# Embedding lookup, pairwise field products and a three-layer MLP

A Trainium2 kernel in raw Bass, and a series of changes to it. Each change is traced through the code, then its result is given.

The batch of 2048 runs as eight super-batches of 256 rows, with 32 field slots of width 64 per row. The 14 smallest tables are split into three bf16 parts and looked up on PE as one-hot products that DVE sums into `rows`; Pool gathers the other slots (and slots 12 and 13 in super-batch 0) with indirect DMAs driven by `index`. PE transposes `rows` group by group, ACT (and DVE in the last super-batch) drains the result to `emb_t`, and PE forms the Gram products that ACT and DVE fold. SP (with Pool in the last super-batch) rearranges the folded products into `pairs` and adds the dense inputs, and PE, ACT and DVE run the three layers. `rows`, `index`, `folded` and `pairs` are double-buffered by parity, and explicit semaphores order every hand-over.

## The inputs

The reference program's inputs, by name, type and shape:

~~~text
dense_ctx: float32 [2048, 16]
ids: int32 [2048, 32]
tbl_0: float32 [12500, 64]
tbl_1: float32 [12500, 64]
tbl_2: float32 [12500, 64]
tbl_3: float32 [1250, 64]
tbl_4: float32 [12500, 64]
tbl_5: float32 [12500, 64]
tbl_6: float32 [12500, 64]
tbl_7: float32 [125000, 64]
tbl_8: float32 [12500, 64]
tbl_9: float32 [1250, 64]
tbl_10: float32 [1000, 64]
tbl_11: float32 [1000, 64]
tbl_12: float32 [1250, 64]
tbl_13: float32 [1000, 64]
tbl_14: float32 [1250, 64]
tbl_15: float32 [1250, 64]
tbl_16: float32 [1250, 64]
tbl_17: float32 [12500, 64]
tbl_18: float32 [1000, 64]
tbl_19: float32 [12500, 64]
tbl_20: float32 [12500, 64]
tbl_21: float32 [125000, 64]
tbl_22: float32 [1000, 64]
tbl_23: float32 [1250, 64]
tbl_24: float32 [1000, 64]
tbl_25: float32 [1250, 64]
tbl_26: float32 [1000, 64]
tbl_27: float32 [1000, 64]
tbl_28: float32 [12500, 64]
tbl_29: float32 [12500, 64]
tbl_30: float32 [1000, 64]
tbl_31: float32 [12500, 64]
W_top1: float32 [512, 512]
b_top1: float32 [512]
W_top2: float32 [512, 256]
b_top2: float32 [256]
W_top3: float32 [256, 1]
~~~

## The kernel

This version passes the check below.

~~~python
from contextlib import ExitStack
import numpy as np
import concourse.bass as bass
from concourse import mybir
BATCH, FIELDS, DIM, DENSE = 2048, 32, 64, 16
HIDDEN1, HIDDEN2 = 512, 256
P = 128
TILES = 2
SUPER = TILES * P
SUPERS = BATCH // SUPER
HALF = FIELDS // 2
QUAD = P // FIELDS
QUADS = SUPER // QUAD
WARM_FIRST, WARM_NEXT, WARM_LAST = 40, 10, 32
BATCH_Q = 8
GRAM_BATCHES = QUADS // BATCH_Q
GROUP_F = 4
GROUPS = FIELDS // GROUP_F
CHUNKS = HALF // QUAD
OT1, OT2 = HIDDEN1 // P, HIDDEN2 // P
VOCAB = [12500, 12500, 12500, 1250, 12500, 12500, 12500, 125000, 12500, 1250, 1000, 1000, 1250, 1000, 1250, 1250,
         1250, 12500, 1000, 12500, 12500, 125000, 1000, 1250, 1000, 1250, 1000, 1000, 12500, 12500, 1000, 12500]
LOOKED_UP = sorted(range(FIELDS), key=lambda f: (VOCAB[f], f))[:14]
GATHERED = [f for f in range(FIELDS) if f not in LOOKED_UP]
SLOT_FIELD = LOOKED_UP + GATHERED
UNITS = len(LOOKED_UP)
FIRST_UNITS = 12
GATHERED_FIRST = [sum(slot >= FIRST_UNITS for slot in range(g * GROUP_F, (g + 1) * GROUP_F)) for g in range(GROUPS)]
GATHERS_IN = [sum(slot >= UNITS for slot in range(g * GROUP_F, (g + 1) * GROUP_F)) for g in range(GROUPS)]
TP = 125
SPAN = [VOCAB[f] // TP for f in LOOKED_UP]
SPAN_MAX = max(SPAN)
assert max(VOCAB[f] for f in LOOKED_UP) < 2048
SPAN_AT = [sum(SPAN[:u]) for u in range(UNITS + 1)]
PARTS = 3
RING = 4
PIECES = [(0, 3), (3, 6), (6, 9), (9, UNITS)]
assert all(SPAN[a] == SPAN[b - 1] for a, b in PIECES)
PIECE_OF = [p for p, (a, b) in enumerate(PIECES) for _ in range(a, b)]
TURN_UNITS = [[]] + [[u] for u in range(GROUPS - 1)]
GRAM_UNITS = [[7, 8], [9, 10], [11, 12], [13]]
assert [u for units in TURN_UNITS + GRAM_UNITS for u in units] == list(range(UNITS))
GRAM_UNITS += [[]] * (GRAM_BATCHES - len(GRAM_UNITS))
READY_MADE = 3
assert READY_MADE < RING and READY_MADE <= PIECES[0][1] and not any(GRAM_UNITS[GRAM_BATCHES - READY_MADE + 1:])
CONVERT_BEFORE = range(GRAM_BATCHES - len(PIECES), GRAM_BATCHES)
assert not any(GRAM_UNITS[CONVERT_BEFORE[0] + 2:])
SP_MOVES = 10
PAUSE = 7
MOVES = [(i, jq) for i in range(QUAD) for jq in range(QUAD)]
LAYER1_BEFORE, LAYER2_BEFORE, LAYER3_BEFORE = (4, 5), 6, 7
EMPTY = 2 * GROUPS
GRAM_EMPTY = 2
Y_EMPTY = 2
def slot_meaning():
    pair = {}
    for a in range(FIELDS):
        for b in range(a + 1, FIELDS):
            pair[a, b] = len(pair)
    rows = np.zeros((P, CHUNKS), np.int64)
    second = np.zeros((FIELDS, HALF), np.int32)
    for n in range(FIELDS):
        for j in range(HALF):
            second[n, j] = j <= n if n < HALF else n - HALF < j
            other = HALF + j if second[n, j] else j
            if n == HALF + j:
                row = len(pair) + j
            else:
                row = pair[tuple(sorted((SLOT_FIELD[n], SLOT_FIELD[other])))]
            rows[(j // CHUNKS) * FIELDS + n, j % CHUNKS] = row
    assert sorted(rows.ravel()) == list(range(HIDDEN1))
    return rows, np.tile(second, (QUAD, QUAD))
def build(nc, ids, tables, dense, w1, b1, w2, b2, w3, identity, second, looked_ids, first_rows, out):
    fp32, i32, bf16, fp16 = mybir.dt.float32, mybir.dt.int32, mybir.dt.bfloat16, mybir.dt.float16
    ALU, ACT, AX = mybir.AluOpType, mybir.ActivationFunctionType, mybir.AxisListType
    ids_v = ids.rearrange("(s t p) f -> s p t f", t=TILES, p=P)
    ctx = ExitStack()
    with ctx:
        def sb(name, shape, dt):
            return ctx.enter_context(nc.sbuf_tensor(name, shape, dt))
        def ps(name, shape, dt):
            return ctx.enter_context(nc.psum_tensor(name, shape, dt))
        def sem(name):
            return ctx.enter_context(nc.semaphore(name))
        index = sb("index", [P, 2, TILES, FIELDS], i32)
        rows = sb("rows", [P, 2, FIELDS, TILES, DIM], fp32)
        emb_t = sb("emb_t", [P, P, FIELDS], fp32)
        folded = sb("folded", [P, 2, QUAD, HALF, QUADS], fp32)
        pairs = sb("pairs", [P, 2, QUAD, CHUNKS, QUADS], fp32)
        h1 = sb("h1", [P, OT1, SUPER], fp32)
        h2 = sb("h2", [P, OT2, SUPER], fp32)
        y = sb("y", [1, BATCH], fp32)
        w1_sb = sb("w1_sb", [P, CHUNKS, HIDDEN1], fp32)
        w2_sb = sb("w2_sb", [P, OT1, HIDDEN2], fp32)
        w3_sb = sb("w3_sb", [P, OT2], fp32)
        b1_sb = sb("b1_sb", [P, OT1], fp32)
        b2_sb = sb("b2_sb", [P, OT2], fp32)
        ident_sb = sb("ident_sb", [P, P], fp32)
        second_sb = sb("second_sb", [P, QUAD * HALF], i32)
        split_sb = sb("split_sb", [TP, SPAN_AT[-1], PARTS, DIM], bf16)
        first_sb = sb("first_sb", [TP, len(PIECES)], fp32)
        ids32 = sb("ids32", [TP, UNITS, SUPER], i32)
        place = sb("place", [TP, UNITS, SUPER], fp16)
        onehot = sb("onehot", [TP, RING, SPAN_MAX, SUPER], bf16)
        spare = [emb_t[0:TP].rearrange("p b f -> p (b f)"), folded[0:TP, 1].rearrange("p i j q -> p (i j q)"),
                 folded[0:TP, 0].rearrange("p i j q -> p (i j q)")]
        per_spare = (UNITS + 2) // 3
        whole = [spare[u // per_spare][:, (SPAN_AT[u] - SPAN_AT[u - u % per_spare]) * DIM:
                                       (SPAN_AT[u + 1] - SPAN_AT[u - u % per_spare]) * DIM] for u in range(UNITS)]
        residue = [h1[0:TP].rearrange("p o b -> p (o b)"), pairs[0:TP, 0].rearrange("p i j q -> p (i j q)")]
        turn_ps = ps("turn_ps", [P, 2, GROUP_F, P], fp32)
        gram_ps = ps("gram_ps", [P, 2, TILES, BATCH_Q // TILES, 2, QUAD * HALF], fp32)
        mlp_ps = ps("mlp_ps", [P, 2, 2, SUPER], fp32)
        turn_bank = [mlp_ps[:, h].rearrange("p a b -> p (a b)").rearrange("p (k b) -> p k b", k=GROUP_F)
                     for h in range(2)] + [turn_ps[:, 0], turn_ps[:, 1]]
        index_loaded = [sem("index_loaded_even"), sem("index_loaded_odd")]
        rows_landed = [[sem(f"rows_landed_{p}_{g}") for g in range(GROUPS)] for p in range(2)]
        weights_loaded = sem("weights_loaded")
        ident_loaded = sem("ident_loaded")
        second_loaded = sem("second_loaded")
        turned = sem("turned")
        turned_drained = sem("turned_drained")
        turned_by_dve = sem("turned_by_dve")
        gram_ready = sem("gram_ready")
        first_copied = sem("first_copied")
        second_copied = sem("second_copied")
        pairs_moved = sem("pairs_moved")
        moved_by_pool = sem("moved_by_pool")
        dense_placed = [sem("dense_placed_even"), sem("dense_placed_odd")]
        layer1_ready = sem("layer1_ready")
        h1_ready = sem("h1_ready")
        layer2_ready = sem("layer2_ready")
        h2_ready = sem("h2_ready")
        layer3_ready = sem("layer3_ready")
        y_ready = sem("y_ready")
        y_stored = sem("y_stored")
        whole_loaded = [sem(f"whole_loaded_{u}") for u in range(UNITS)]
        first_loaded = sem("first_loaded")
        ids32_first = [sem(f"ids32_first_{p}") for p in range(len(PIECES))]
        ids32_loaded = sem("ids32_loaded")
        ids_converted = sem("ids_converted")
        high_split = sem("high_split")
        high_taken = sem("high_taken")
        middle_split = sem("middle_split")
        table_split = sem("table_split")
        onehot_ready = sem("onehot_ready")
        lookup_ready = sem("lookup_ready")
        looked_up = sem("looked_up")
        gathers_begun = sem("gathers_begun")
        paused = sem("paused")
        folds_begun = sem("folds_begun")
        block = ctx.enter_context(nc.Block())
        ids_v = ids.rearrange("(s t p) f -> s p t f", t=TILES, p=P)
        WEIGHTS = 5
        def move_cells(engine, i, jq, parity):
            return engine.dma_start(pairs[FIELDS * jq:FIELDS * (jq + 1), parity, i],
                                    folded[FIELDS * i:FIELDS * (i + 1), parity, i, CHUNKS * jq:CHUNKS * (jq + 1), :])
        @block.sync
        def _(sp):
            sp.dma_start(index[:, 0], ids_v[0]).then_inc(index_loaded[0], 16)
            sp.dma_start(index[:, 1], ids_v[1]).then_inc(index_loaded[1], 16)
            sp.dma_start(first_sb[:], first_rows).then_inc(first_loaded, 16)
            sp.dma_start(ident_sb[:], identity).then_inc(ident_loaded, 16)
            for u, f in enumerate(LOOKED_UP):
                sp.dma_start(whole[u], tables[f].rearrange("(p c) d -> p (c d)", p=TP)).then_inc(whole_loaded[u], 16)
                if u < len(PIECES):
                    us = slice(*PIECES[u])
                    sp.dma_start(ids32[:, us], looked_ids[0:1, us].to_broadcast([TP, PIECES[u][1] - PIECES[u][0], SUPER])
                                 ).then_inc(ids32_first[u], 16)
            sp.dma_start(second_sb[:], second).then_inc(second_loaded, 16)
            for to, of in ((w1_sb, w1), (b1_sb, b1), (w2_sb, w2), (b2_sb, b2), (w3_sb, w3)):
                sp.dma_start(to[:], of).then_inc(weights_loaded, 16)
            def rearrange_pairs(s, parity, own=len(MOVES)):
                sp.wait_ge(second_copied, GRAM_EMPTY + GRAM_BATCHES * (s + 1))
                for i, jq in MOVES[:own]:
                    move_cells(sp, i, jq, parity).then_inc(pairs_moved, 16)
                sp.wait_ge(pairs_moved, 16 * (len(MOVES) * s + own))
                if own < len(MOVES):
                    sp.wait_ge(moved_by_pool, 16 * (len(MOVES) - own))
                for jj in range(CHUNKS):
                    sp.dma_start(pairs[HALF + jj:P:FIELDS + CHUNKS, parity, :, jj, :],
                                 dense[s].rearrange("(a b) (i q) -> b a i q", b=CHUNKS, i=QUAD)[jj]
                                 ).then_inc(dense_placed[parity], 16)
            def refill_index(s, parity):
                sp.wait_ge(turned, GROUPS * (s - 1))
                sp.dma_start(index[:, parity], ids_v[s]).then_inc(index_loaded[parity], 16)
            def refill_ids32(s):
                sp.wait_ge(ids_converted, len(PIECES) * s)
                sp.dma_start(ids32[:], looked_ids[bass.ds(s, 1)].to_broadcast([TP, UNITS, SUPER])
                             ).then_inc(ids32_loaded, 16)
            refill_ids32(1)
            with sp.Fori(0, SUPERS // 2 - 1) as pair:
                refill_index(2 * pair + 2, 0)
                refill_ids32(2 * pair + 2)
                rearrange_pairs(2 * pair, 0)
                refill_index(2 * pair + 3, 1)
                refill_ids32(2 * pair + 3)
                rearrange_pairs(2 * pair + 1, 1)
            refill_ids32(SUPERS)
            rearrange_pairs(SUPERS - 2, 0)
            rearrange_pairs(SUPERS - 1, 1, own=SP_MOVES)
            sp.wait_ge(y_ready, Y_EMPTY + SUPERS)
            sp.dma_start(out.rearrange("b o -> o b"), y[:]).then_inc(y_stored, 16)
            sp.wait_ge(y_stored, 16)
        @block.gpsimd
        def _(pool):
            def gather(s, parity, turn, begin=UNITS):
                pool.wait_ge(index_loaded[parity], 16 * (turn + 1))
                pool.wait_ge(turned_drained, EMPTY + GROUPS * (s - 1))
                pool.sem_inc(gathers_begun, 1)
                for slot in range(begin, FIELDS):
                    f = SLOT_FIELD[slot]
                    for t in range(TILES):
                        nc.gpsimd.indirect_dma_start(
                            rows[:, parity, slot, t, :], None, tables[f][:, :],
                            bass.IndirectOffsetOnAxis(index[:, parity, t, f:f + 1], 0),
                        ).then_inc(rows_landed[parity][slot // GROUP_F], 16)
                        for _ in range(PAUSE):
                            pool.sem_inc(paused, 1)
            gather(0, 0, 0, begin=FIRST_UNITS)
            gather(1, 1, 0)
            with pool.Fori(1, SUPERS // 2) as pair:
                gather(2 * pair, 0, pair)
                gather(2 * pair + 1, 1, pair)
            pool.wait_ge(second_copied, GRAM_EMPTY + GRAM_BATCHES * SUPERS)
            for i, jq in MOVES[SP_MOVES:]:
                move_cells(pool, i, jq, 1).then_inc(moved_by_pool, 16)
        @block.tensor
        def _(pe):
            def transpose_group(s, parity, turn, g, banks):
                if g == 0:
                    pe.wait_ge(looked_up, FIRST_UNITS + UNITS * s)
                if GATHERED_FIRST[g]:
                    more = (1 - parity) * (GATHERED_FIRST[g] - GATHERS_IN[g])
                    pe.wait_ge(rows_landed[parity][g], 16 * TILES * (GATHERS_IN[g] * (turn + 1) + more))
                if g == 1:
                    pe.wait_ge(y_ready, Y_EMPTY + s - 1)
                if g >= banks and banks == 2:
                    pe.wait_ge(turned_drained, EMPTY + GROUPS * s + g - 1)
                elif g >= banks:
                    if g % 2:
                        pe.wait_ge(turned_by_dve, (g - 1) // 2 - 1)
                    else:
                        pe.wait_ge(turned_drained, EMPTY + GROUPS * s + g // 2 - 1)
                for k in range(GROUP_F):
                    last = nc.tensor.transpose(turn_bank[g % banks][:, k, :],
                                               rows[:, parity, GROUP_F * g + k].rearrange("p t d -> p (t d)"), ident_sb[:])
                last.then_inc(turned, 1)
            def look_up(s, u, first=False):
                n = u if first else UNITS * s - (UNITS - FIRST_UNITS) + u
                if first or u >= FIRST_UNITS:
                    pe.wait_ge(table_split, u + 1)
                if u >= 2:
                    pe.wait_ge(looked_up, n - 1)
                pe.wait_ge(onehot_ready, n + 1)
                for t in range(TILES):
                    for c in range(SPAN[u]):
                        last = nc.tensor.matmul(
                            turn_ps[:, u % 2].rearrange("p k b -> p (k b)")[:, t * PARTS * DIM:(t + 1) * PARTS * DIM],
                            onehot[:, u % RING, c, P * t:P * (t + 1)],
                            split_sb[:, SPAN_AT[u] + c].rearrange("p a d -> p (a d)"),
                            start=(c == 0), stop=(c == SPAN[u] - 1))
                last.then_inc(lookup_ready, 1)
            def gram_batch(s, k):
                pe.wait_ge(second_copied, GRAM_EMPTY + GRAM_BATCHES * s + k - 1)
                for u in range(BATCH_Q):
                    quad = BATCH_Q * k + u
                    t, q = u % TILES, (BATCH_Q * k + u) // TILES
                    e = emb_t[DIM * t:DIM * (t + 1), QUAD * q:QUAD * (q + 1), :]
                    last = nc.tensor.matmul(gram_ps[:, k % 2, t, u // TILES].rearrange("p h ij -> p (h ij)"),
                                            e.rearrange("p b f -> p (b f)"),
                                            e.rearrange("p b (h j) -> p h b j", h=2),
                                            start=True, stop=True)
                last.then_inc(gram_ready, 1)
            def layer1_tile(s, o, parity, turn):
                if o == 0:
                    pe.wait_ge(dense_placed[parity], 16 * CHUNKS * (turn + 1))
                if o == OT1 // 2:
                    pe.wait_ge(y_ready, Y_EMPTY + s)
                for jj in range(CHUNKS):
                    last = nc.tensor.matmul(mlp_ps[:, o // 2, o % 2, :], w1_sb[:, jj, P * o:P * (o + 1)],
                                            pairs[:, parity, :, jj, :], start=(jj == 0), stop=(jj == CHUNKS - 1))
                if o % 2:
                    last.then_inc(layer1_ready, 1)
            def layer2(s):
                for o in range(OT2):
                    for k in range(OT1):
                        if o == 0 and k != 1:
                            pe.wait_ge(h1_ready, OT1 * s + max(k + 1, 2))
                        last = nc.tensor.matmul(mlp_ps[:, 0, o, :], w2_sb[:, k, P * o:P * (o + 1)], h1[:, k, :],
                                                start=(k == 0), stop=(k == OT1 - 1))
                last.then_inc(layer2_ready, 1)
            def layer3(s):
                for k in range(OT2):
                    pe.wait_ge(h2_ready, OT2 * s + k + 1)
                    last = nc.tensor.matmul(mlp_ps[0:1, 1, 0, :], w3_sb[:, k:k + 1], h2[:, k, :],
                                            start=(k == 0), stop=(k == OT2 - 1))
                last.then_inc(layer3_ready, 1)
            def stay_warm(products):
                for _ in range(products):
                    nc.tensor.transpose(gram_ps[:, 0, 0].rearrange("p u h ij -> p (u h ij)")[:, 0:P], ident_sb[:], ident_sb[:])
            def step(s, parity, turn, mlp=True, ahead=True):
                for g in range(GROUPS):
                    if ahead:
                        for u in TURN_UNITS[g]:
                            look_up(s + 1, u)
                    if not ahead and g == GROUPS - 1:
                        pe.wait_ge(second_copied, GRAM_EMPTY + GRAM_BATCHES * s)
                        stay_warm(WARM_LAST)
                    transpose_group(s, parity, turn, g, 2 if ahead else 4)
                if not ahead:
                    stay_warm(WARM_NEXT)
                for k in range(GRAM_BATCHES):
                    if ahead:
                        for u in GRAM_UNITS[k]:
                            look_up(s + 1, u)
                    if k == 0:
                        if ahead:
                            pe.wait_ge(turned_drained, EMPTY + GROUPS * (s + 1))
                        else:
                            pe.wait_ge(turned_drained, EMPTY + GROUPS * s + GROUPS // 2)
                            pe.wait_ge(turned_by_dve, GROUPS // 2)
                    if mlp and k in LAYER1_BEFORE:
                        for o in range(OT1 // 2):
                            layer1_tile(s - 1, OT1 // 2 * LAYER1_BEFORE.index(k) + o, 1 - parity, turn - 1 + parity)
                    if mlp and k == LAYER2_BEFORE:
                        layer2(s - 1)
                    if mlp and k == LAYER3_BEFORE:
                        layer3(s - 1)
                    gram_batch(s, k)
            pe.wait_ge(ident_loaded, 16)
            for u in range(FIRST_UNITS):
                stay_warm(WARM_FIRST if u == 0 else WARM_NEXT)
                look_up(0, u, first=True)
            step(0, 0, 0, mlp=False)
            pe.wait_ge(weights_loaded, 16 * WEIGHTS)
            with pe.Fori(0, SUPERS // 2 - 1) as pair:
                step(2 * pair + 1, 1, pair)
                step(2 * pair + 2, 0, pair + 1)
            step(SUPERS - 1, 1, SUPERS // 2 - 1, mlp=False, ahead=False)
            for s in (SUPERS - 2, SUPERS - 1):
                for o in range(OT1):
                    layer1_tile(s, o, s % 2, s // 2)
                layer2(s)
                layer3(s)
        def drain_turned(engine, copy, done, s, g, banks):
            engine.wait_ge(turned, GROUPS * s + g + 1)
            copy(emb_t[:, :, GROUP_F * g:GROUP_F * (g + 1)],
                 turn_bank[g % banks].rearrange("p f b -> p b f")).then_inc(done, 1)
        def part(u, which):
            return split_sb[:, SPAN_AT[u]:SPAN_AT[u + 1], which, :]
        def table_rows(u, flat):
            return flat[:, 0:SPAN[u] * DIM].rearrange("p (c d) -> p c d", d=DIM)
        @block.scalar
        def _(act):
            act.sem_inc(turned_drained, EMPTY)
            def layer1_half(s, half):
                act.wait_ge(layer1_ready, 2 * s + half + 1)
                for o in (2 * half, 2 * half + 1):
                    nc.scalar.activation(h1[:, o, :], mlp_ps[:, half, o % 2, :], ACT.Relu,
                                         bias=b1_sb[:, o:o + 1]).then_inc(h1_ready, 1)
            def convert(s, piece, first=False):
                if first:
                    act.wait_ge(ids32_first[piece], 16)
                elif piece == 0:
                    act.wait_ge(ids32_loaded, 16 * s)
                us = slice(*PIECES[piece])
                nc.scalar.activation(place[:, us, :], ids32[:, us, :], ACT.Identity,
                                     bias=first_sb[:, piece:piece + 1]).then_inc(ids_converted, 1)
            def layer2_drain(s):
                act.wait_ge(layer2_ready, s + 1)
                for o in range(OT2):
                    nc.scalar.activation(h2[:, o, :], mlp_ps[:, 0, o, :], ACT.Relu,
                                         bias=b2_sb[:, o:o + 1]).then_inc(h2_ready, 1)
            def step(s, parity, mlp=True, ahead=True):
                for g in range(0, GROUPS, 1 if ahead else 2):
                    drain_turned(act, nc.scalar.copy, turned_drained, s, g, 2 if ahead else 4)
                for k in range(GRAM_BATCHES):
                    if mlp and k in LAYER1_BEFORE:
                        layer1_half(s - 1, LAYER1_BEFORE.index(k))
                    if mlp and k == LAYER2_BEFORE:
                        layer2_drain(s - 1)
                    if ahead and k in CONVERT_BEFORE:
                        convert(s + 2, CONVERT_BEFORE.index(k))
                    act.wait_ge(gram_ready, GRAM_BATCHES * s + k + 1)
                    nc.scalar.copy(folded[:, parity, :, :, BATCH_Q * k:BATCH_Q * (k + 1)].rearrange("p i j (q t) -> p (i j) q t", t=TILES),
                                   gram_ps[:, k % 2, :, :, 0, :].rearrange("p t q ij -> p ij q t")).then_inc(first_copied, 1)
            def high(u):
                act.wait_ge(whole_loaded[u], 16)
                nc.scalar.copy(part(u, 0), table_rows(u, whole[u])).then_inc(high_split, 1)
            def middle(u):
                act.wait_ge(high_taken, u + 1)
                nc.scalar.copy(part(u, 1), table_rows(u, residue[u % 2])).then_inc(middle_split, 1)
            act.wait_ge(first_loaded, 16)
            convert(0, 0, first=True)
            high(0)
            high(1)
            for piece in range(1, len(PIECES)):
                convert(0, piece, first=True)
            for u in range(UNITS):
                middle(u)
                if u + 2 < UNITS:
                    high(u + 2)
            act.wait_ge(onehot_ready, FIRST_UNITS)
            for piece in range(len(PIECES)):
                convert(1, piece)
            step(0, 0, mlp=False)
            act.wait_ge(weights_loaded, 16 * WEIGHTS)
            with act.Fori(0, SUPERS // 2 - 1) as pair:
                step(2 * pair + 1, 1)
                step(2 * pair + 2, 0)
            step(SUPERS - 1, 1, mlp=False, ahead=False)
            for s in (SUPERS - 2, SUPERS - 1):
                layer1_half(s, 0)
                layer1_half(s, 1)
                layer2_drain(s)
        @block.vector
        def _(dve):
            dve.sem_inc(second_copied, GRAM_EMPTY)
            dve.sem_inc(y_ready, Y_EMPTY)
            def layer3_drain(s):
                dve.wait_ge(layer3_ready, s + 1)
                nc.vector.tensor_copy(y[:, bass.ds(s * SUPER, SUPER)].rearrange("o (t q i) -> o i q t", i=QUAD, t=TILES),
                                      mlp_ps[0:1, 1, 0, :].rearrange("o (i q t) -> o i q t", i=QUAD, t=TILES)).then_inc(y_ready, 1)
            def make_onehot(s, u):
                dve.wait_ge(ids_converted, len(PIECES) * s + PIECE_OF[u] + 1)
                for c in range(SPAN[u]):
                    last = nc.vector.tensor_scalar(onehot[:, u % RING, c, :], place[:, u, :],
                                                   float(c), None, ALU.is_equal)
                last.then_inc(onehot_ready, 1)
            def add_parts(s, u, parity, first=False):
                dve.wait_ge(lookup_ready, (u if first else UNITS * s - (UNITS - FIRST_UNITS) + u) + 1)
                nc.vector.reduce_sum(
                    rows[:, parity, u, :, :],
                    turn_ps[:, u % 2].rearrange("p k b -> p (k b)")[:, 0:TILES * PARTS * DIM]
                    .rearrange("p (t a d) -> p t d a", t=TILES, a=PARTS), AX.X).then_inc(looked_up, 1)
            def follow(s, units, parity):
                for u in units:
                    add_parts(s, u, parity)
                    if u + READY_MADE < UNITS:
                        make_onehot(s, u + READY_MADE)
            def step(s, parity, mlp=True, ahead=True):
                if not ahead:
                    for g in range(1, GROUPS, 2):
                        drain_turned(dve, nc.vector.tensor_copy, turned_by_dve, s, g, 4)
                if ahead:
                    for g in range(GROUPS):
                        follow(s + 1, TURN_UNITS[g], 1 - parity)
                for k in range(GRAM_BATCHES):
                    if ahead:
                        follow(s + 1, GRAM_UNITS[k], 1 - parity)
                        if k >= GRAM_BATCHES - READY_MADE:
                            make_onehot(s + 2, k - (GRAM_BATCHES - READY_MADE))
                    if mlp and k == LAYER3_BEFORE:
                        layer3_drain(s - 1)
                    dve.wait_ge(first_copied, GRAM_BATCHES * s + k + 1)
                    dve.sem_inc(folds_begun, 1)
                    nc.vector.copy_predicated(
                        folded[:, parity, :, :, BATCH_Q * k:BATCH_Q * (k + 1)].rearrange("p i j (q t) -> p (i j) q t", t=TILES),
                        second_sb[:].unsqueeze(2).unsqueeze(2).to_broadcast([P, QUAD * HALF, BATCH_Q // TILES, TILES]),
                        gram_ps[:, k % 2, :, :, 1, :].rearrange("p t q ij -> p ij q t")).then_inc(second_copied, 1)
            def take_high(u):
                if u >= 2:
                    dve.wait_ge(table_split, u - 1)
                dve.wait_ge(high_split, u + 1)
                nc.vector.tensor_tensor(table_rows(u, residue[u % 2]), table_rows(u, whole[u]), part(u, 0),
                                        ALU.subtract).then_inc(high_taken, 1)
            def low(u):
                dve.wait_ge(middle_split, u + 1)
                nc.vector.tensor_tensor(part(u, 2), table_rows(u, residue[u % 2]), part(u, 1),
                                        ALU.subtract).then_inc(table_split, 1)
            take_high(0)
            for u in range(UNITS):
                if RING <= u < FIRST_UNITS:
                    add_parts(0, u - RING, 0, first=True)
                if u < FIRST_UNITS:
                    make_onehot(0, u)
                if u + 1 < UNITS:
                    take_high(u + 1)
                low(u)
            for u in range(FIRST_UNITS - RING, FIRST_UNITS):
                add_parts(0, u, 0, first=True)
            for u in range(READY_MADE):
                make_onehot(1, u)
            dve.wait_ge(second_loaded, 16)
            step(0, 0, mlp=False)
            with dve.Fori(0, SUPERS // 2 - 1) as pair:
                step(2 * pair + 1, 1)
                step(2 * pair + 2, 0)
            step(SUPERS - 1, 1, mlp=False, ahead=False)
            layer3_drain(SUPERS - 2)
            layer3_drain(SUPERS - 1)
def kernel(**inputs):
    import concourse.bacc as bacc
    from concourse.bass_utils import run_bass_kernel_spmd
    nc = bacc.Bacc("TRN2", target_bir_lowering=False, num_devices=1)
    arrays = {}
    def given(name, a):
        a = np.ascontiguousarray(a)
        arrays[name] = a
        return nc.dram_tensor(name, a.shape, mybir.dt.from_np(a.dtype), kind="ExternalInput").ap()
    rows, second = slot_meaning()
    x = {k: np.asarray(v) for k, v in inputs.items()}
    ids = given("ids", x["ids"])
    tables = [given(f"tbl_{f}", x[f"tbl_{f}"]) for f in range(FIELDS)]
    dense = given("dense", x["dense_ctx"].reshape(SUPERS, TILES, P // QUAD, QUAD, DENSE).transpose(0, 4, 3, 2, 1)
                  .reshape(SUPERS, DENSE, SUPER))
    w1 = given("w1", x["W_top1"][rows])
    b1 = given("b1", x["b_top1"].reshape(OT1, P).T)
    w2 = given("w2", x["W_top2"].reshape(OT1, P, HIDDEN2).transpose(1, 0, 2))
    b2 = given("b2", x["b_top2"].reshape(OT2, P).T)
    w3 = given("w3", x["W_top3"].reshape(OT2, P).T)
    identity = given("identity", np.eye(P, dtype=np.float32))
    second = given("second", second)
    looked_ids = x["ids"][:, LOOKED_UP].reshape(SUPERS, SUPER, UNITS).transpose(0, 2, 1)
    looked_ids = given("looked_ids", np.concatenate([looked_ids, looked_ids[-1:]]))
    first_rows = given("first_rows", np.stack([-SPAN[a] * np.arange(TP, dtype=np.float32) for a, _ in PIECES], axis=1))
    out = nc.dram_tensor("out", (BATCH, 1), mybir.dt.float32, kind="ExternalOutput").ap()
    build(nc, ids, tables, dense, w1, b1, w2, b2, w3, identity, second, looked_ids, first_rows, out)
    return run_bass_kernel_spmd(nc, [arrays], core_ids=[0]).results[0]["out"]
~~~

## The check

Each version is built for the chip and then run in the instruction-level simulator with its race detector on. The run must end, and the outputs must be finite and agree with the reference within bounds. A version can fail by a data race (a PSUM bank conflict among them), a semaphore race, a deadlock, NaN or inf, wrong values, a read of memory that it has not written, or a refusal by the build. The simulator fills memory that was never written with NaN and refuses most reads of bytes that still belong to an earlier tile.

## Change 1, to the kernel above

This one passes the check and is taken as given; a later change starts from it.

~~~diff
--- before.py
+++ after.py
@@ -46,7 +46,6 @@
 CONVERT_BEFORE = range(GRAM_BATCHES - len(PIECES), GRAM_BATCHES)
 assert not any(GRAM_UNITS[CONVERT_BEFORE[0] + 2:])
 SP_MOVES = 10
-PAUSE = 7
 MOVES = [(i, jq) for i in range(QUAD) for jq in range(QUAD)]
 LAYER1_BEFORE, LAYER2_BEFORE, LAYER3_BEFORE = (4, 5), 6, 7
 EMPTY = 2 * GROUPS
@@ -147,7 +146,6 @@
         lookup_ready = sem("lookup_ready")
         looked_up = sem("looked_up")
         gathers_begun = sem("gathers_begun")
-        paused = sem("paused")
         folds_begun = sem("folds_begun")
         block = ctx.enter_context(nc.Block())
         ids_v = ids.rearrange("(s t p) f -> s p t f", t=TILES, p=P)
@@ -215,8 +213,6 @@
                             rows[:, parity, slot, t, :], None, tables[f][:, :],
                             bass.IndirectOffsetOnAxis(index[:, parity, t, f:f + 1], 0),
                         ).then_inc(rows_landed[parity][slot // GROUP_F], 16)
-                        for _ in range(PAUSE):
-                            pool.sem_inc(paused, 1)
             gather(0, 0, 0, begin=FIRST_UNITS)
             gather(1, 1, 0)
             with pool.Fori(1, SUPERS // 2) as pair:
~~~

## Change 2, to the kernel above

This one passes the check and is taken as given; a later change starts from it.

~~~diff
--- before.py
+++ after.py
@@ -215,8 +215,6 @@
                             rows[:, parity, slot, t, :], None, tables[f][:, :],
                             bass.IndirectOffsetOnAxis(index[:, parity, t, f:f + 1], 0),
                         ).then_inc(rows_landed[parity][slot // GROUP_F], 16)
-                        for _ in range(PAUSE):
-                            pool.sem_inc(paused, 1)
             gather(0, 0, 0, begin=FIRST_UNITS)
             gather(1, 1, 0)
             with pool.Fori(1, SUPERS // 2) as pair:
~~~

## Change 3, on top of change 2

~~~diff
--- before.py
+++ after.py
@@ -1,4 +1,5 @@
 from contextlib import ExitStack
+from itertools import count
 import numpy as np
 import concourse.bass as bass
 from concourse import mybir
@@ -46,7 +47,7 @@
 CONVERT_BEFORE = range(GRAM_BATCHES - len(PIECES), GRAM_BATCHES)
 assert not any(GRAM_UNITS[CONVERT_BEFORE[0] + 2:])
 SP_MOVES = 10
-PAUSE = 7
+PAUSE = 384
 MOVES = [(i, jq) for i in range(QUAD) for jq in range(QUAD)]
 LAYER1_BEFORE, LAYER2_BEFORE, LAYER3_BEFORE = (4, 5), 6, 7
 EMPTY = 2 * GROUPS
@@ -82,7 +83,7 @@
             return ctx.enter_context(nc.psum_tensor(name, shape, dt))
         def sem(name):
             return ctx.enter_context(nc.semaphore(name))
-        index = sb("index", [P, 2, TILES, FIELDS], i32)
+        index = sb("index", [P, SUPERS, TILES, FIELDS], i32)
         rows = sb("rows", [P, 2, FIELDS, TILES, DIM], fp32)
         emb_t = sb("emb_t", [P, P, FIELDS], fp32)
         folded = sb("folded", [P, 2, QUAD, HALF, QUADS], fp32)
@@ -90,6 +91,7 @@
         h1 = sb("h1", [P, OT1, SUPER], fp32)
         h2 = sb("h2", [P, OT2, SUPER], fp32)
         y = sb("y", [1, BATCH], fp32)
+        pause = sb("pause", [P, PAUSE], fp32)
         w1_sb = sb("w1_sb", [P, CHUNKS, HIDDEN1], fp32)
         w2_sb = sb("w2_sb", [P, OT1, HIDDEN2], fp32)
         w3_sb = sb("w3_sb", [P, OT2], fp32)
@@ -113,7 +115,8 @@
         mlp_ps = ps("mlp_ps", [P, 2, 2, SUPER], fp32)
         turn_bank = [mlp_ps[:, h].rearrange("p a b -> p (a b)").rearrange("p (k b) -> p k b", k=GROUP_F)
                      for h in range(2)] + [turn_ps[:, 0], turn_ps[:, 1]]
-        index_loaded = [sem("index_loaded_even"), sem("index_loaded_odd")]
+        first_index_loaded = sem("first_index_loaded")
+        index_loaded = sem("index_loaded")
         rows_landed = [[sem(f"rows_landed_{p}_{g}") for g in range(GROUPS)] for p in range(2)]
         weights_loaded = sem("weights_loaded")
         ident_loaded = sem("ident_loaded")
@@ -146,7 +149,6 @@
         onehot_ready = sem("onehot_ready")
         lookup_ready = sem("lookup_ready")
         looked_up = sem("looked_up")
-        gathers_begun = sem("gathers_begun")
         paused = sem("paused")
         folds_begun = sem("folds_begun")
         block = ctx.enter_context(nc.Block())
@@ -157,8 +159,7 @@
                                     folded[FIELDS * i:FIELDS * (i + 1), parity, i, CHUNKS * jq:CHUNKS * (jq + 1), :])
         @block.sync
         def _(sp):
-            sp.dma_start(index[:, 0], ids_v[0]).then_inc(index_loaded[0], 16)
-            sp.dma_start(index[:, 1], ids_v[1]).then_inc(index_loaded[1], 16)
+            sp.dma_start(index[:, 0], ids_v[0]).then_inc(first_index_loaded, 16)
             sp.dma_start(first_sb[:], first_rows).then_inc(first_loaded, 16)
             sp.dma_start(ident_sb[:], identity).then_inc(ident_loaded, 16)
             for u, f in enumerate(LOOKED_UP):
@@ -167,6 +168,7 @@
                     us = slice(*PIECES[u])
                     sp.dma_start(ids32[:, us], looked_ids[0:1, us].to_broadcast([TP, PIECES[u][1] - PIECES[u][0], SUPER])
                                  ).then_inc(ids32_first[u], 16)
+            sp.dma_start(index[:, 1:], ids_v[1:].rearrange("s p t f -> p s t f")).then_inc(index_loaded, 16)
             sp.dma_start(second_sb[:], second).then_inc(second_loaded, 16)
             for to, of in ((w1_sb, w1), (b1_sb, b1), (w2_sb, w2), (b2_sb, b2), (w3_sb, w3)):
                 sp.dma_start(to[:], of).then_inc(weights_loaded, 16)
@@ -190,10 +192,8 @@
                              ).then_inc(ids32_loaded, 16)
             refill_ids32(1)
             with sp.Fori(0, SUPERS // 2 - 1) as pair:
-                refill_index(2 * pair + 2, 0)
                 refill_ids32(2 * pair + 2)
                 rearrange_pairs(2 * pair, 0)
-                refill_index(2 * pair + 3, 1)
                 refill_ids32(2 * pair + 3)
                 rearrange_pairs(2 * pair + 1, 1)
             refill_ids32(SUPERS)
@@ -204,22 +204,26 @@
             sp.wait_ge(y_stored, 16)
         @block.gpsimd
         def _(pool):
-            def gather(s, parity, turn, begin=UNITS):
-                pool.wait_ge(index_loaded[parity], 16 * (turn + 1))
-                pool.wait_ge(turned_drained, EMPTY + GROUPS * (s - 1))
-                pool.sem_inc(gathers_begun, 1)
+            pauses = count()
+            def gather(s, begin=UNITS):
                 for slot in range(begin, FIELDS):
                     f = SLOT_FIELD[slot]
+                    if s >= 2 and (slot == begin or slot % GROUP_F == 0):
+                        pool.wait_ge(turned_drained, EMPTY + GROUPS * (s - 2) + slot // GROUP_F + 1)
                     for t in range(TILES):
                         nc.gpsimd.indirect_dma_start(
-                            rows[:, parity, slot, t, :], None, tables[f][:, :],
-                            bass.IndirectOffsetOnAxis(index[:, parity, t, f:f + 1], 0),
-                        ).then_inc(rows_landed[parity][slot // GROUP_F], 16)
-            gather(0, 0, 0, begin=FIRST_UNITS)
-            gather(1, 1, 0)
-            with pool.Fori(1, SUPERS // 2) as pair:
-                gather(2 * pair, 0, pair)
-                gather(2 * pair + 1, 1, pair)
+                            rows[:, s % 2, slot, t, :], None, tables[f][:, :],
+                            bass.IndirectOffsetOnAxis(index[:, s, t, f:f + 1], 0),
+                        ).then_inc(rows_landed[s % 2][slot // GROUP_F], 16)
+                        before = next(pauses)
+                        if before:
+                            pool.wait_ge(paused, before)
+                        nc.gpsimd.memset(pause[:], 0.0).then_inc(paused, 1)
+            pool.wait_ge(first_index_loaded, 16)
+            gather(0, begin=FIRST_UNITS)
+            pool.wait_ge(index_loaded, 16)
+            for s in range(1, SUPERS):
+                gather(s)
             pool.wait_ge(second_copied, GRAM_EMPTY + GRAM_BATCHES * SUPERS)
             for i, jq in MOVES[SP_MOVES:]:
                 move_cells(pool, i, jq, 1).then_inc(moved_by_pool, 16)
~~~

The change holds all ids in `index`, unrolls the gathers with a `turned_drained` wait per group, and follows each gather with a `memset` of `pause` chained through `paused`. Two things are to be checked: whether each `turned_drained` threshold means that the group's earlier `rows` have been transposed, and whether `first_index_loaded` and `index_loaded` cover every part of `index` before a gather reads it.

For s from 2 to 7 the new wait stands at slots 14, 16, 20, 24 and 28, the first gathered slots of groups 3 to 7. At s = 2 and group 3 it asks for 16 + 0 + 3 + 1 = 20: the initial 16 plus four drains of super-batch 0. Of four drains one needed `turned` at 4 or more, which the last transpose of group 3 raises, and PE completes matmuls in program order. Super-batches 0 to 5 run with `ahead=True`, so ACT drains all eight groups and every threshold counts likewise. `rows_landed[0][3]` had reached its 128 before new DMAs add to it.

SP fills `index[:, 0]` with 16 on `first_index_loaded` and `index[:, 1:]` with 16 on `index_loaded`; Pool waits for the first before `gather(0, ...)` and for the second before s = 1 to 7. Each part is written once.

Memset n, from 1 to 291, waits for `paused` at n, so all earlier ones have ended. Buffers total 209,968 bytes per partition, within the 208 KiB that the Trainium skill's SBUF page calls usable.

Verdict: it passes the check.

Result: the version passed the check.

## Change 4, on top of change 3

~~~diff
--- before.py
+++ after.py
@@ -168,7 +168,6 @@
                     us = slice(*PIECES[u])
                     sp.dma_start(ids32[:, us], looked_ids[0:1, us].to_broadcast([TP, PIECES[u][1] - PIECES[u][0], SUPER])
                                  ).then_inc(ids32_first[u], 16)
-            sp.dma_start(index[:, 1:], ids_v[1:].rearrange("s p t f -> p s t f")).then_inc(index_loaded, 16)
             sp.dma_start(second_sb[:], second).then_inc(second_loaded, 16)
             for to, of in ((w1_sb, w1), (b1_sb, b1), (w2_sb, w2), (b2_sb, b2), (w3_sb, w3)):
                 sp.dma_start(to[:], of).then_inc(weights_loaded, 16)
@@ -183,9 +182,6 @@
                     sp.dma_start(pairs[HALF + jj:P:FIELDS + CHUNKS, parity, :, jj, :],
                                  dense[s].rearrange("(a b) (i q) -> b a i q", b=CHUNKS, i=QUAD)[jj]
                                  ).then_inc(dense_placed[parity], 16)
-            def refill_index(s, parity):
-                sp.wait_ge(turned, GROUPS * (s - 1))
-                sp.dma_start(index[:, parity], ids_v[s]).then_inc(index_loaded[parity], 16)
             def refill_ids32(s):
                 sp.wait_ge(ids_converted, len(PIECES) * s)
                 sp.dma_start(ids32[:], looked_ids[bass.ds(s, 1)].to_broadcast([TP, UNITS, SUPER])
~~~

The change deletes the function `refill_index` and the `dma_start` that loads `index[:, 1:]` and increments `index_loaded`. Two things are to be checked: whether `pool.wait_ge(index_loaded, 16)` has an increment elsewhere that satisfies it, and whether `index[:, s]` is written for every `s` that `gather` uses.

Pool runs `gather(0, begin=FIRST_UNITS)`, 40 DMAs, and then meets `pool.wait_ge(index_loaded, 16)`. In the version it starts from, those 16 came from the one `dma_start` into `index[:, 1:]`, which goes; the load of `index[:, 0]` raises `first_index_loaded`, and `refill_index` was defined there without a call. `index_loaded` stays at 0 and Pool stops before `gather(1)`.

The same deletion leaves `index[:, 1]` to `index[:, 7]` unwritten, a second fault. The gathers that would read them stand behind the wait, so the wait is met first.

PE completes `step(0, ...)` from the rows of super-batch 0. In super-batch 1, groups 0 to 2 hold looked-up slots alone and turn, bringing `turned` to 11. Group 3 needs `rows_landed[1][3]` at 16 * 2 * 2 = 64, from slots 14 and 15 of `gather(1)`, and has 0. ACT's next drain needs `turned` at 12, DVE's `add_parts(2, 3)` needs PE's next look-up, and SP's `rearrange_pairs` needs DVE's folds. All wait on PE, PE waits on Pool, and Pool waits for an increment that never comes.

Verdict: it deadlocks.

Result: the version deadlocked.

~~~text
DeadlockException: Deadlock detected!
simulate(): machine quiescent with 7 timeline(s) still parked — deadlock:
  The program has branches, so an instruction said to be still to come may never run.
  Core 0: PL is stuck at I-456 (RegisterMove, just before kernel.py:210): index_loaded (Sem101) is 0 and must be >= 16. Nothing found on this core adds to it.
  Core 0: DVE is stuck at I-4595 (TensorReduce, kernel.py:431): lookup_ready (Sem164) is 29 and must be >= 30. PE I-2574 (Matmult, kernel.py:256) adds 1 on each pass of its loop, and PE is stuck in that loop at I-2634; 27 more instructions would add to it.
[cut]
~~~

## Change 5, on top of change 1

~~~diff
--- before.py
+++ after.py
@@ -46,6 +46,7 @@
 CONVERT_BEFORE = range(GRAM_BATCHES - len(PIECES), GRAM_BATCHES)
 assert not any(GRAM_UNITS[CONVERT_BEFORE[0] + 2:])
 SP_MOVES = 10
+PAUSE = 320
 MOVES = [(i, jq) for i in range(QUAD) for jq in range(QUAD)]
 LAYER1_BEFORE, LAYER2_BEFORE, LAYER3_BEFORE = (4, 5), 6, 7
 EMPTY = 2 * GROUPS
@@ -89,6 +90,7 @@
         h1 = sb("h1", [P, OT1, SUPER], fp32)
         h2 = sb("h2", [P, OT2, SUPER], fp32)
         y = sb("y", [1, BATCH], fp32)
+        pause = sb("pause", [P, PAUSE], fp32)
         w1_sb = sb("w1_sb", [P, CHUNKS, HIDDEN1], fp32)
         w2_sb = sb("w2_sb", [P, OT1, HIDDEN2], fp32)
         w3_sb = sb("w3_sb", [P, OT2], fp32)
@@ -213,6 +215,7 @@
                             rows[:, parity, slot, t, :], None, tables[f][:, :],
                             bass.IndirectOffsetOnAxis(index[:, parity, t, f:f + 1], 0),
                         ).then_inc(rows_landed[parity][slot // GROUP_F], 16)
+                        nc.gpsimd.memset(pause[:], 0.0)
             gather(0, 0, 0, begin=FIRST_UNITS)
             gather(1, 1, 0)
             with pool.Fori(1, SUPERS // 2) as pair:
~~~

The change allocates a buffer `pause` of `PAUSE = 320` columns and has `gather` issue `nc.gpsimd.memset(pause[:], 0.0)` after each indirect gather, with no semaphore. Two things are to be checked: whether successive writes of `pause` on the Pool engine are ordered as the race detector requires, and whether `pause` fits in SBUF beside the other buffers.

At slot 12 of the first call, t = 0 issues a gather and then `nc.gpsimd.memset(pause[:], 0.0)`, and t = 1 issues the same pair again. Both memsets write all 128 partitions by 320 columns of `pause`. Neither carries a `then_inc`; the gathers' increments go to `rows_landed`, for which PE waits, and Pool's waits on `index_loaded` and `turned_drained` stand before the slot loop.

The Trainium skill's GPSIMD page says that an instruction's completion gates whatever waits on its semaphore and does not hold back the next Pool instruction. No wait therefore orders the second write of `pause` after the first, and the race detector has two unsynchronised writes of the same bytes. A chip would not be harmed: each Q7 core writes its own 16 partitions, finishing its share of one instruction before the next, and both values are zero.

The other buffers take 206,896 bytes per partition and `pause` takes 320 * 4 = 1,280, together 208,176 of the about 212,800 usable. Space is sufficient, so the kernel runs as far as the second memset at slot 12, where the two writes race.

Verdict: it fails with a data race.

Result: the version failed with a data race.

~~~text
RaceCondition: Single-core race (core 0)
WRITE(pause) without proper synchronization with prior op WRITE(pause) which is Pool instruction #6, but this WRITE is only synchronized with Pool instructions through #4.
Prior Instruction I-273 :  PL Memset out=[dt.float32@pause_set:[[320, 128], [1, 320]]] mode=Const constant=0 
Current Instruction I-277 :  PL Memset out=[dt.float32@pause_set:[[320, 128], [1, 320]]] mode=Const constant=0 
~~~
